# A change to a kernel

A Trainium2 kernel in Tile for eight cores. Each change is traced through the code before it is run; then its result is given, and at the end why.

## The inputs

From the reference program:

~~~python
kernel_name = 'mk_metaformer_d1_conv_nhwc256_r4_6ef7ac'
~~~

The reference program's inputs, by name, type and shape, before any split over the cores:

~~~text
x: bfloat16 [4, 48, 48, 64]
L0_conv_W_qkv: bfloat16 [64, 192]
L0_conv_b_qkv: bfloat16 [192]
L0_conv_W_proj: bfloat16 [64, 64]
L0_conv_b_proj: bfloat16 [64]
L0_ffn_router_w: bfloat16 [8, 64]
L0_ffn_w1: bfloat16 [8, 682, 64]
L0_ffn_w2: bfloat16 [8, 64, 682]
L0_ffn_w3: bfloat16 [8, 682, 64]
~~~

## The kernel

This version passes the check below.

~~~python
import numpy as np
import ml_dtypes
import concourse.bass as bass
from concourse import mybir
F32 = mybir.dt.float32
BF = mybir.dt.bfloat16
F16 = mybir.dt.float16
U16 = mybir.dt.uint16
U32 = mybir.dt.uint32
ALU = mybir.AluOpType
ACT = mybir.ActivationFunctionType
AX = mybir.AxisListType
CAP = 168
HT = 114
NE = 8
CH = (2, 0, 1)
SCALE = 8 ** -0.5
def input_shard_spec():
    return {"x": (("core_a", "core_b"), None, None, None)}
def _consts():
    p = np.arange(128)
    inv = 1.0 / 10000.0 ** (np.arange(2) / 2.0)
    n = np.arange(64)
    d = p % 8
    pos = np.where(d[:, None] < 4, (n // 8)[None, :], (n % 8)[None, :])
    ang = pos * inv[d % 2][:, None]
    f = np.zeros((128, 0), np.float32)
    cols = {}
    def add(store, name, a):
        cols[name] = (store["w"], a.shape[1])
        store["a"].append(a)
        store["w"] += a.shape[1]
    fs = {"a": [], "w": 0}
    add(fs, "cos", np.cos(ang).astype(np.float32))
    add(fs, "sin", np.sin(ang).astype(np.float32))
    h = (p % 64) // 8
    add(fs, "hmask", (h[:, None] == np.arange(8)[None, :]).astype(np.float32))
    add(fs, "eoff", np.tile(CAP * np.arange(8, dtype=np.float32)[None, :], (128, 1)))
    add(fs, "io8", np.tile(1.0 * np.arange(8, dtype=np.float32)[None, :], (128, 1)))
    add(fs, "qmask", (p[:, None] // 16 == np.arange(8)[None, :]).astype(np.float32))
    add(fs, "mhalf", np.full((128, 4), -0.5, np.float32))
    add(fs, "identf", np.eye(128, dtype=np.float32)[:, 0:9])
    bs = {"a": [], "w": 0}
    add(bs, "ident", np.eye(128))
    add(bs, "tri", 1.0 * (p[:, None] < p[None, :]))
    reg = np.where(n // 8 < 4, 0, np.where(n // 8 < 6, 1, 2))
    oh = (np.arange(3)[:, None] == reg[None, :]) * 1.0
    r1 = np.zeros((8, 128))
    r1[:3] = np.tile(oh, (1, 2))
    r2 = np.zeros((8, 512))
    r2[:3] = np.tile(-1e30 * (1 - oh), (1, 8))
    ss = {"a": [], "w": 0}
    add(ss, "noh", -np.kron(np.eye(8), np.ones((1, 64))))
    add(ss, "reg1", r1)
    add(ss, "reg2", r2)
    sa = np.concatenate(ss["a"], 1).astype(ml_dtypes.bfloat16)
    fa = np.concatenate(fs["a"], 1).astype(np.float32)
    ba = np.concatenate(bs["a"], 1).astype(ml_dtypes.bfloat16)
    io = (p[:, None] % 16 == p[None, :] % 16).astype(np.float16)
    return fa, ba, sa, io, cols
def kernel(tc, ins, outs):
    nc = tc.nc
    out = outs[0]
    fa, ba, sa, io, cols = _consts()
    sa_d = nc.inline_tensor(sa, "const_small")
    fa_d = nc.inline_tensor(fa, "const_f32")
    ba_d = nc.inline_tensor(ba, "const_bf16")
    io_d = nc.inline_tensor(io, "const_f16")
    import contextlib
    with contextlib.ExitStack() as es:
        cst = es.enter_context(tc.sbuf_pool(name="cst", bufs=1))
        wk = es.enter_context(tc.sbuf_pool(name="wk", bufs=1))
        ps = es.enter_context(tc.psum_pool(name="ps", bufs=1))
        V, A, G, T = nc.vector, nc.scalar, nc.gpsimd, nc.tensor
        SL = NE * CAP
        x = ins["x"]
        pid = nc.sync.partition_id()
        hh = pid % 2
        xf = x[0].rearrange("h w c -> (h w) c").rearrange("(t a p) c -> a p t c", a=2, p=128)
        xa = cst.tile([128, 9, 64], BF, name="xa")
        nc.sync.dma_start(out=xa[:, 6:9, :], in_=xf[bass.ds(hh, 1), :, 6:9, :].squeeze(0))
        nc.sync.dma_start(out=xa[:, 0:6, :], in_=xf[bass.ds(hh, 1), :, 0:6, :].squeeze(0))
        ba_s = cst.tile([128, ba.shape[1]], BF, name="ba_s")
        A.dma_start(out=ba_s[:], in_=ba_d[:, :])
        fa_s = cst.tile([128, fa.shape[1]], F32, name="fa_s")
        A.dma_start(out=fa_s[:], in_=fa_d[:, :])
        sa_s = cst.tile([8, sa.shape[1]], BF, name="sa_s")
        A.dma_start(out=sa_s[:], in_=sa_d[:, :])
        ones = cst.tile([128, 128], BF, name="ones")
        V.memset(ones[:], 1.0)
        def cf(name):
            o, w = cols[name]
            return fa_s[:, o:o + w]
        def cb(name):
            o, w = cols[name]
            return ba_s[:, o:o + w]
        def cs(name, r):
            o, w = cols[name]
            return sa_s[0:r, o:o + w]
        wqkv = cst.tile([65, 192], BF, name="wqkv")
        G.dma_start(out=wqkv[0:64, :], in_=ins["L0_conv_W_qkv"][:, :])
        G.dma_start(out=wqkv[64:65, :], in_=ins["L0_conv_b_qkv"][:].unsqueeze(0))
        wp = cst.tile([65, 64], BF, name="wp")
        G.dma_start(out=wp[0:64, :], in_=ins["L0_conv_W_proj"][:, :])
        G.dma_start(out=wp[64:65, :], in_=ins["L0_conv_b_proj"][:].unsqueeze(0))
        rw = cst.tile([8, 64], BF, name="rw")
        G.dma_start(out=rw[:], in_=ins["L0_ffn_router_w"][:, :])
        io_s = cst.tile([128, 128], F16, name="io_s")
        G.dma_start(out=io_s[:], in_=io_d[:, :])
        xr2 = x[0].rearrange("(r a) w c -> a r (w c)", a=2)
        xres = cst.tile([128, 3, 3, 64], BF, name="xres")
        for i in CH:
            r0 = 8 * i + 2
            segs = [(0, 8, r0)] if i < 2 else [(0, 6, r0), (6, 8, 0)]
            for (a, b, r) in segs:
                nc.sync.dma_start(
                    out=xres[16 * a:16 * b, i].rearrange("p s c -> p (s c)"),
                    in_=xr2[bass.ds(hh, 1), r:r + b - a, :].squeeze(0).rearrange("r (k d) -> r k d", k=16))
        wT, wtail = [], []
        for nm in ("L0_ffn_w1", "L0_ffn_w3"):
            t = cst.tile([128, 1, 2736], BF, name=f"T{nm}")
            u = cst.tile([128, 1, 16], BF, name=f"U{nm}")
            wf = ins[nm][:, :, :].rearrange("e h c -> (e h c)").rearrange("(r k) -> r k", k=128)
            V.memset(t[:, 0, 2728:2736], 0.0)
            nc.sync.dma_start_transpose(out=t[:, :, 0:2720], in_=wf[0:2720, :])
            nc.sync.dma_start_transpose(out=u[:], in_=wf[2712:2728, :])
            wT.append(t)
            wtail.append(u)
        w2n = cst.tile([128, 4, 684], BF, name="w2n")
        V.memset(w2n[:, :, 682:684], 0.0)
        nc.sync.dma_start(out=w2n[:, :, 0:682], in_=ins["L0_ffn_w2"][:, :, :].rearrange("e c h -> (e c) h").rearrange("(g p) h -> p g h", p=128))
        w2T = cst.tile([HT, 4, 6, 2, 2, 64], BF, name="w2T")
        zz = cst.tile([96, SL // 96 * 128], BF, name="zz")
        G.memset(zz[:], 0.0)
        xd, xg = [], []
        for c in range(3):
            t = tc.dram_tile([SL, 128], BF, name=f"xd{c}")
            nc.sync.dma_start(out=t[:, :].rearrange("(p a) c -> p (a c)", p=96), in_=zz[:])
            xd.append(t)
            xg.append(cst.tile([128, 1, SL], BF, name=f"xg{c}"))
        def prep_w(g):
            for hf in range(2):
                tp = ps.tile([HT, 3, 128], BF, name="w2tp", tag="m0")
                for k in range(3):
                    o = 2 * HT * k + hf
                    T.transpose(tp[:, k, :], w2n[:, g, o:o + 2 * HT - 1:2], cb("ident"))
                A.copy(w2T[:, g, 3 * hf:3 * hf + 3].rearrange("p q e d c -> p (q e) d c"), tp[:].rearrange("p q (e c) -> p (q e) c", e=2).unsqueeze(2).to_broadcast([HT, 6, 2, 64]))
        wr = cst.tile([65, 128], BF, name="wr")
        wv4 = wqkv[:, 0:128].rearrange("p (a b c) -> p a b c", b=2, c=2)
        wr4 = wr[:, :].rearrange("p (a b c) -> p a b c", b=2, c=2)
        V.tensor_scalar(wr4[:, :, 0, :], wv4[:, :, 1, :], -1.0, None, ALU.mult)
        V.tensor_copy(wr4[:, :, 1, :], wv4[:, :, 0, :])
        rwx = cst.tile([9, 64], F32, name="rwx")
        rsum = cst.tile([8, 1], F32, name="rsum")
        rwT = cst.tile([64, 9], F32, name="rwT")
        rhi = cst.tile([65, 9], BF, name="rhi")
        rlo = cst.tile([65, 9], BF, name="rlo")
        wpT = cst.tile([64, 65], F32, name="wpT")
        m2f = cst.tile([65, 9], F32, name="m2f")
        mhi = cst.tile([65, 9], BF, name="mhi")
        mlo = cst.tile([65, 9], BF, name="mlo")
        def prep_router():
            V.memset(rwx[:], 1.0 / 64.0)
            V.tensor_reduce(rsum[:], rw[:], AX.X, ALU.add)
            V.tensor_scalar(rsum[:], rsum[:], -1.0 / 64.0, None, ALU.mult)
            V.tensor_scalar(rwx[0:8, :], rw[:], rsum[:], None, ALU.add)
            rt_ps = ps.tile([64, 9], F32, name="rt_ps", tag="w0")
            T.transpose(rt_ps[:], rwx[:], cf("identf")[0:9, 0:9])
            V.tensor_copy(rwT[:], rt_ps[:])
            V.tensor_copy(rhi[0:64], rwT[:])
            V.tensor_tensor(rlo[0:64], rwT[:], rhi[0:64], ALU.subtract)
            V.memset(rhi[64:65], 0.0)
            V.memset(rlo[64:65], 0.0)
            wpt_ps = ps.tile([64, 66], BF, name="wpt_ps", tag="w1")
            T.transpose(wpt_ps[:, 0:65], wp[:], cb("ident")[0:65, 0:65])
            V.tensor_copy(wpT[:], wpt_ps[:, 0:65])
            m2_ps = ps.tile([65, 9], F32, name="m2_ps", tag="w0")
            T.matmul(m2_ps[:], lhsT=wpT[:], rhs=rwT[:], start=True, stop=True)
            V.tensor_copy(m2f[:], m2_ps[:])
            V.tensor_copy(mhi[:], m2f[:])
            V.tensor_tensor(mlo[:], m2f[:], mhi[:], ALU.subtract)
        xnT, V2, QKbd, atw = [], [], [], []
        for c in range(3):
            t = cst.tile([65, 384], BF, name=f"xnT{c}")
            (G if c else V).memset(t[64:65, :], 1.0)
            xnT.append(t)
            t = cst.tile([128, 3, 2, 4, 2, 9], BF, name=f"V2{c}")
            G.memset(t[:], 0.0)
            V.memset(t[0:64, :, :, :, 0, 8:9], 1.0)
            V.memset(t[64:128, :, :, :, 1, 8:9], 1.0)
            V2.append(t)
            t = cst.tile([128, 3, 128], BF, name=f"QKbd{c}")
            V.memset(t[0:64, :, 64:128], 0.0)
            V.memset(t[64:128, :, 0:64], 0.0)
            QKbd.append(t)
            t = cst.tile([65, 384], BF, name=f"atw{c}")
            (G if c else V).memset(t[64:65, :], 1.0)
            atw.append(t)
        yT = cst.tile([128, 3, NE, CAP], BF, name="yT")
        x2a = cst.tile([128, 3, 3, 64], F32, name="x2a")
        gat = cst.tile([128, 3, 2, 3], F32, name="gat")
        grw = cst.tile([128, 3, 2, 3], F32, name="grw")
        Ma = cst.tile([128, 3, 3, 8], BF, name="Ma")
        spill = {}
        wid = cst.tile([128, 3, 24], U16, name="wid")
        mhalf = cf("mhalf")
        last_exp = []
        cnt = [0]
        def rsqrt(ci, dst, ssq, eps):
            v = wk.tile([128, 3], F32, name=f"rsv{ci}")
            V.tensor_scalar(v[:], ssq, 1.0 / 64.0, eps, ALU.mult, ALU.add)
            with tc.high_priority():
                G.tensor_tensor(dst, v[:], mhalf[:, 0:3], ALU.pow)
        def chunk(ci):
            i = CH[ci]
            nt = lambda shape, dt, name: wk.tile(shape, dt, name=f"{name}{ci}")
            pt = lambda shape, dt, name, tag: ps.tile(shape, dt, name=name, tag=f"{tag}{ci}")
            xt = xa[:, 3 * i:3 * i + 3, :]
            s = nt([128, 3], F32, "ln_s")
            V.tensor_reduce(s[:], xt, AX.X, ALU.add)
            xc = nt([128, 3, 64], F32, "ln_xc")
            V.scalar_tensor_tensor(xc[:], s[:].unsqueeze(2).to_broadcast([128, 3, 64]), -1.0 / 64.0, xt, ALU.mult, ALU.add)
            sq = nt([128, 3, 64], F32, "ln_sq")
            V.tensor_tensor(sq[:], xc[:], xc[:], ALU.mult)
            ssq = nt([128, 3], F32, "ln_ssq")
            V.tensor_reduce(ssq[:], sq[:], AX.X, ALU.add)
            rs = nt([128, 3], F32, "ln_rs")
            rsqrt(ci, rs[:], ssq[:], 1e-6)
            xn = nt([128, 3, 64], BF, "xn")
            V.tensor_tensor(xn[:], xc[:], rs[:].unsqueeze(2).to_broadcast([128, 3, 64]), ALU.mult)
            yield
            tp = pt([64, 384], BF, "tp", "m")
            for j in range(3):
                T.transpose(tp[:, 128 * j:128 * j + 128], xn[:, j, :], cb("ident"))
            XT = xnT[ci]
            A.copy(XT[0:64, :], tp[:])
            XT3 = XT[:].rearrange("p (j t) -> p j t", j=3)
            t1 = nt([128, 6, 64], BF, "rope1")
            t2 = nt([128, 6, 64], BF, "rope2")
            rot = nt([128, 6, 64], BF, "rot")
            for (w, dst, tab, tg) in ((wqkv, t1, "cos", "m"), (wr, t2, "sin", "m")):
                qk = pt([128, 2, 192], F32, "qk", tg)
                for a in range(2):
                    for g in range(2):
                        T.matmul(qk[64 * g:64 * g + 64, a, :], lhsT=w[:, 64 * a:64 * a + 64],
                                 rhs=XT3[:, :, 64 * g:64 * g + 64], start=True, stop=True)
                V.tensor_tensor(dst[:], qk[:].rearrange("p a (j n) -> p (a j) n", j=3), cf(tab).unsqueeze(1).to_broadcast([128, 6, 64]), ALU.mult)
            V.tensor_tensor(rot[:], t1[:], t2[:], ALU.add)
            yield
            bd = QKbd[ci]
            for g in range(2):
                G.tensor_copy(bd[64 * g:64 * g + 64, :, 64 * g:64 * g + 64], rot[64 * g:64 * g + 64, 0:3])
            ex = nt([128, 3, 8, 64], BF, "qkex")
            hm = cf("hmask")
            for h in (7, 0, 1, 2, 6, 3, 4, 5):
                if h >= 6:
                    A.activation(ex[:, :, h, :], rot[:, 3:6], ACT.Copy, scale=hm[:, h:h + 1])
                else:
                    V.tensor_scalar(ex[:, :, h, :], rot[:, 3:6], hm[:, h:h + 1], None, ALU.mult)
            vp = pt([128, 3, 2, 4, 8], F32, "vp", "m")
            wv = wqkv[:, 128:192].rearrange("p (a b d) -> p b a d", b=2, d=8)
            for j in range(3):
                for a in range(2):
                    for b in range(2):
                        T.matmul(vp[64 * b:64 * b + 64, j, a], lhsT=XT3[:, j, 64 * a:64 * a + 64], rhs=wv[:, b], start=True, stop=True)
            v2 = V2[ci]
            for b in range(2):
                A.copy(v2[64 * b:64 * b + 64, :, :, :, b, 0:8].rearrange("p j a h d -> p (j a) h d"), vp[64 * b:64 * b + 64].rearrange("p j a h d -> p (j a) h d"))
            xrp = pt([64, 384], BF, "xrp", "m")
            for q in range(3):
                T.transpose(xrp[:, 128 * q:128 * q + 128], xres[:, i, q, :], cb("ident"))
            xrT = nt([65, 384], BF, "xrT")
            G.memset(xrT[64:65, :], 0.0)
            A.copy(xrT[0:64, :], xrp[:])
            yield
            pv = pt([128, 3, 4, 2, 2, 9], F32, "pv", "m")
            at = nt([128, 3, 4, 2, 8], BF, "at")
            msk = (i == 2)
            for j in range(3):
                S = ps.tile([128, 512], F32, name="S", tag=("w0" if j == 1 else f"s{ci}"))
                cnt[0] += 1
                T.matmul(S[:], lhsT=bd[:, j, :], rhs=ex[:, j].rearrange("p h n -> p (h n)"), start=True, stop=not msk)
                if msk:
                    T.matmul(S[:], lhsT=cs("reg1", 3), rhs=cs("reg2", 3), start=False, stop=True)
                mx = nt([128, 8], BF, "mx")
                V.tensor_reduce(mx[:], S[:].rearrange("p (h n) -> p h n", h=8), AX.X, ALU.max)
                mt = ps.tile([8, 128], BF, name="mt", tag="w1")
                T.transpose(mt[:], mx[:], cb("ident"))
                mT = nt([8, 128], BF, "mT")
                V.tensor_copy(mT[:], mt[:])
                T.matmul(S[:], lhsT=mT[:], rhs=cs("noh", 8), start=False, stop=True, skip_group_check=True)
                Pr = nt([128, 512], BF, f"Pr{j}_")
                last_exp.append(A.activation(Pr[:], S[:], ACT.Exp, scale=SCALE))
                PT = nt([128, 4, 128], BF, f"PT{j}_")
                nc.sync.dma_start_transpose(out=PT[:], in_=Pr[:])
                yield
                for h in range(4):
                    T.matmul(pv[:, j, h].rearrange("p a b d -> p a (b d)"), lhsT=PT[:, h, :], rhs=v2[:, j, :, h].rearrange("p a b d -> p a (b d)"), start=True, stop=True)
            rec = nt([128, 12, 2, 2], F32, "rec")
            pv5 = pv[:].rearrange("p j h a b d -> p (j h) a b d")
            V.reciprocal(rec[:], pv5[:, :, :, :, 8])
            for a in range(2):
                V.tensor_tensor(at[64 * a:64 * a + 64].rearrange("p j h b d -> p (j h) b d"), pv5[64 * a:64 * a + 64, :, a, :, 0:8],
                                rec[64 * a:64 * a + 64, :, a].unsqueeze(3).to_broadcast([64, 12, 2, 8]), ALU.mult)
            atp = pt([64, 3, 2, 64], BF, "atp", "m")
            for j in range(3):
                T.transpose(atp[:, j].rearrange("p g n -> p (g n)"), at[:, j].rearrange("p h b d -> p (h b d)"), cb("ident"))
            AW = atw[ci][0:64, :].rearrange("p (s w) -> p s w", s=8)
            for j in range(3):
                src = atp[:, j].rearrange("p g (s u) -> p g s u", s=8)
                for (u0, u1) in ([(0, 8)] if j < 2 else [(0, 6), (6, 8)]):
                    w0 = (16 * j + 4 + 2 * u0) % 48
                    dst = AW[:, :, w0:w0 + 2 * (u1 - u0)].rearrange("p s (u g) -> p g s u", g=2)
                    A.copy(dst, src[:, :, :, u0:u1])
            yield
            A3 = atw[ci][:].rearrange("p (t s) -> p t s", s=3)
            raw = pt([128, 3, 9], F32, "raw", "m")
            for q in range(3):
                xs = xrT[:, 128 * q:128 * q + 128]
                T.matmul(raw[:, q, :], lhsT=xs, rhs=rhi[:], start=True, stop=False)
                T.matmul(raw[:, q, :], lhsT=xs, rhs=rlo[:], start=False, stop=False)
                T.matmul(raw[:, q, :], lhsT=A3[:, :, q], rhs=mhi[:], start=False, stop=False)
                T.matmul(raw[:, q, :], lhsT=A3[:, :, q], rhs=mlo[:], start=False, stop=True)
            raws = nt([128, 3, 9], F32, "raws")
            V.tensor_copy(raws[:], raw[:])
            pr = pt([128, 3, 64], F32, "pr", "m")
            for q in range(3):
                T.matmul(pr[:, q, :], lhsT=A3[:, :, q], rhs=wp[:], start=True, stop=True)
            x2 = x2a[:, ci]
            V.tensor_tensor(x2, pr[:], xres[:, i], ALU.add)
            xc = nt([128, 3, 64], F32, "ln_xc")
            V.tensor_tensor(xc[:], x2, raws[:, :, 8:9].to_broadcast([128, 3, 64]), ALU.subtract)
            sq = nt([128, 3, 64], F32, "ln_sq")
            A.activation(sq[:], xc[:], ACT.Square)
            ssq = nt([128, 3], F32, "ln_ssq")
            V.tensor_reduce(ssq[:], sq[:], AX.X, ALU.add)
            rs = nt([128, 3], F32, "ln_rs")
            rsqrt(ci, rs[:], ssq[:], 1e-5)
            yield
            B8 = [128, 3, 8]
            t8 = nt([128, 3, 8], F32, "t8")
            e8 = nt([128, 3, 8], U32, "e8")
            for q in range(3):
                V.max(t8[:, q, :], raws[:, q, 0:8])
            for q in range(3):
                V.max_index(e8[:, q, :], t8[:, q, :], raws[:, q, 0:8])
            ef = nt([128, 2, 3], F32, "ef")
            V.tensor_copy(ef[:], e8[:, :, 0:2].rearrange("p q k -> p k q"))
            oh = nt([128, 2, 3, 8], F32, "oh")
            V.tensor_tensor(oh[:].rearrange("p k q e -> p (k q) e"), ef[:].rearrange("p k q -> p (k q)").unsqueeze(2).to_broadcast([128, 6, 8]),
                            cf("io8").unsqueeze(1).to_broadcast([128, 6, 8]), ALU.is_equal)
            M = Ma[:, ci]
            V.tensor_tensor(M, oh[:, 0], oh[:, 1], ALU.add)
            rk = pt([128, 3, 8], F32, "rk", "m")
            for q in range(3):
                T.matmul(rk[:, q, :], lhsT=cb("tri"), rhs=M[:, q, :], start=True, stop=(q == 0))
                for qp in range(q):
                    T.matmul(rk[:, q, :], lhsT=ones[:], rhs=M[:, qp, :], start=False, stop=(qp == q - 1))
            xnd = nt([128, 3, 2, 64], BF, "xnd")
            spill[ci] = (oh, xnd)
            V.tensor_tensor(xnd[:, :, 0, :], xc[:], rs[:].unsqueeze(2).to_broadcast([128, 3, 64]), ALU.mult)
            A.copy(xnd[:, :, 1, :], xnd[:, :, 0, :])
            B28 = [128, 2, 3, 8]
            rks = nt([128, 3, 8], F32, "rks")
            inv = nt([128, 3, 8], F32, "inv")
            V.tensor_scalar(inv[:], rk[:], float(CAP), 65536.0, ALU.is_ge, ALU.mult)
            V.tensor_tensor(rks[:], rk[:], cf("eoff").unsqueeze(1).to_broadcast(B8), ALU.add)
            V.tensor_tensor(rks[:], rks[:], inv[:], ALU.add)
            tt = nt(B28, F32, "tt")
            idr = nt([128, 2, 3], F32, "idr")
            V.tensor_tensor(tt[:], oh[:], rks[:].unsqueeze(1).to_broadcast(B28), ALU.mult)
            V.tensor_reduce(idr[:], tt[:], AX.X, ALU.add)
            iu = nt([128, 2, 3], U32, "iu")
            V.tensor_copy(iu[:], idr[:])
            scs = []
            for q in range(3):
                for k in range(2):
                    sc = G.indirect_dma_start(xd[ci][:, :], bass.IndirectOffsetOnAxis(ap=iu[:, k, q:q + 1], axis=0),
                                              xnd[:, q].rearrange("p a c -> p (a c)"), None, oob_is_err=False)
                    for o in scs:
                        tc.declare_no_dep(sc.ins, o.ins, reason="disjoint rows")
                    scs.append(sc)
            xt_i = nc.sync.dma_start_transpose(out=xg[ci][:], in_=xd[ci][:, :])
            for o in scs:
                tc.add_manual_dep(xt_i.ins, o.ins.name, mybir.DependencyInfo(mybir.DependencyClass.Sync, mybir.DependencyReason.DATA), reason="gather after all scatters")
            yield
            d9 = nt([128, 3, 9], F32, "d9")
            V.tensor_tensor(d9[:, :, 0:8], raws[:, :, 0:8], t8[:, :, 0:1].to_broadcast(B8), ALU.subtract)
            V.tensor_tensor(d9[:, :, 8], t8[:, :, 1], t8[:, :, 0], ALU.subtract)
            V.tensor_tensor(d9[:], d9[:], rs[:].unsqueeze(2).to_broadcast([128, 3, 9]), ALU.mult)
            th = nt([128, 3, 9], F32, "th")
            A.activation(th[:], d9[:], ACT.Tanh, scale=0.5)
            z = nt([128, 3, 9], F32, "z")
            V.tensor_scalar(z[:], th[:], -1.0, 1.0, ALU.mult, ALU.add)
            V.reciprocal(z[:], z[:])
            V.scalar_tensor_tensor(z[:], th[:], 1.0, z[:], ALU.add, ALU.mult)
            Z = nt([128, 3], F32, "Z")
            V.tensor_reduce(Z[:], z[:, :, 0:8], AX.X, ALU.add)
            den = nt([128, 3], F32, "den")
            V.scalar_tensor_tensor(den[:], Z[:], 1e-9, z[:, :, 8], ALU.mult, ALU.add)
            V.tensor_scalar(den[:], den[:], 1.0, None, ALU.add)
            gt = grw[:, ci]
            V.reciprocal(gt[:, 0, :], den[:])
            V.tensor_tensor(gt[:, 1, :], gt[:, 0, :], z[:, :, 8], ALU.mult)
            val = nt([128, 2, 3], F32, "val")
            V.tensor_scalar(val[:], idr[:], 60000.0, None, ALU.is_lt)
            V.tensor_tensor(gat[:, ci], gt, val[:], ALU.mult)
            idx = nt([128, 2, 3], F32, "idx")
            V.tensor_scalar(idx[:], idr[:], float(SL - 1), None, ALU.min)
            D = nt([128, 6, 8], F16, "D")
            V.tensor_tensor(D[:], idx[:].rearrange("p k s -> p (k s)").unsqueeze(2).to_broadcast([128, 6, 8]), cf("qmask").unsqueeze(1).to_broadcast([128, 6, 8]), ALU.mult)
            for k in range(2):
                wps = pt([128, 24], F32, "wps", "m")
                T.matmul(wps[:], lhsT=io_s[:], rhs=D[:, 3 * k:3 * k + 3, :].rearrange("p a b -> p (a b)"), start=True, stop=True)
                V.tensor_copy(wid[64 * k:64 * k + 64, ci, :], wps[64 * k:64 * k + 64, :])
            yield
        def tails():
            for u, t in zip(wtail, wT):
                with tc.issue_after(last_exp[0].ins):
                    A.copy(t[:, 0, 2720:2728], u[:, 0, 8:16])
        HB = [("w0", "w1"), ("s0", "s1"), ("m1", "m2")]
        yps = {}
        def ffn_h(c, e, hf):
            hb = HB[(2 * (NE * c + e) + hf) % 3]
            h1 = ps.tile([HT, 3, CAP], F32, name="h1", tag=hb[0])
            h3 = ps.tile([HT, 3, CAP], F32, name="h3", tag=hb[1])
            lo = 64 * hf
            for m in range(3):
                r = 341 * e + HT * m
                for (hp, w) in ((h1, wT[0]), (h3, wT[1])):
                    T.matmul(hp[:, m, :], lhsT=w[lo:lo + 64, 0, r:r + HT], rhs=xg[c][lo:lo + 64, 0, e * CAP:(e + 1) * CAP], start=True, stop=True)
            hs_t = wk.tile([HT, 3, CAP], BF, name="hsil", bufs=4)
            hh_t = wk.tile([HT, 3, CAP], BF, name="hprod", bufs=4)
            with tc.issue_after(last_exp[-1].ins):
                A.activation(hs_t[:], h1[:], ACT.Silu)
            V.tensor_tensor(hh_t[:], hs_t[:], h3[:], ALU.mult)
            return hh_t
        def ffn_y(c, e, hts):
            if e % 3 == 0:
                yps[c] = ps.tile([128, 3, CAP], F32, name="yp", tag="m0")
            yp = yps[c]
            for q in range(6):
                T.matmul(yp[:, e % 3, :], lhsT=w2T[:, e // 2, q, e % 2].rearrange("p d c -> p (d c)"),
                         rhs=hts[q // 3][:, q % 3, :], start=(q == 0), stop=(q == 5))
            if e % 3 == 2 or e == NE - 1:
                eb = e - e % 3
                A.copy(yT[:, c, eb:e + 1, :], yp[:, 0:e + 1 - eb, :])
        obs = []
        def combine(ci):
            g = wk.tile([128, 384], BF, name="yg", bufs=2)
            G.indirect_copy(g[:], yT[:, ci].rearrange("p e c -> p (e c)"), wid[:, ci, :], True)
            pab = ps.tile([128, 3, 2, 64], F32, name="pab", tag="s2")
            o1 = wk.tile([128, 3, 64], F32, name="o1", bufs=2)
            ob = cst.tile([128, 3, 64], BF, name=f"ob{ci}")
            for q in range(3):
                T.matmul(pab[:, q].rearrange("p k c -> p (k c)"), lhsT=g[:, 128 * q:128 * q + 128], rhs=cb("ident"), start=True, stop=True)
            for q in range(3):
                V.scalar_tensor_tensor(o1[:, q, :], pab[:, q, 0], gat[:, ci, 0, q:q + 1], x2a[:, ci, q, :], ALU.mult, ALU.add)
            for q in range(3):
                V.scalar_tensor_tensor(ob[:, q, :], pab[:, q, 1], gat[:, ci, 1, q:q + 1], o1[:, q, :], ALU.mult, ALU.add)
            obs.append(ob)
        def spill_flag():
            ct = ps.tile([1, 24], F32, name="ct", tag="w0")
            for q in range(3):
                T.matmul(ct[:].rearrange("p (c e) -> p c e", c=3), lhsT=ones[:, 0:1], rhs=Ma[:, :, q, :], start=(q == 0), stop=(q == 2))
            cm = cst.tile([1, 1], F32, name="cm")
            V.tensor_reduce(cm[:], ct[:], AX.X, ALU.max)
            ci_ = cst.tile([1, 1], mybir.dt.int32, name="cmi")
            V.tensor_copy(ci_[:], cm[:])
            return ci_
        def spill_fix():
            for ci in range(3):
                oh, xnd = spill[ci]
                sx = wk.tile([128, 384], BF, name="sx")
                sp = ps.tile([128, 384], BF, name="spx", tag="w0")
                for q in range(3):
                    T.transpose(sp[:, 128 * q:128 * q + 128], xnd[:, q].rearrange("p a c -> p (a c)"), cb("ident"))
                A.copy(sx[:], sp[:])
                dg = wk.tile([128, 2, 3], F32, name="sdg")
                V.tensor_tensor(dg[:], grw[:, ci], gat[:, ci], ALU.subtract)
                go = wk.tile([128, 2, 3, 8], F32, name="sgo")
                V.tensor_tensor(go[:], oh[:], dg[:].unsqueeze(3).to_broadcast([128, 2, 3, 8]), ALU.mult)
                V.tensor_tensor(go[:, 0], go[:, 0], go[:, 1], ALU.add)
                for e in range(NE):
                    hp = []
                    for m in range(6):
                        lo = 64 * (m // 3)
                        r = 341 * e + HT * (m % 3)
                        pr2 = []
                        for t, w in enumerate(wT):
                            h = ps.tile([HT, 384], F32, name=f"sh{t}", tag=HB[m % 3][t])
                            T.matmul(h[:], lhsT=w[lo:lo + 64, 0, r:r + HT], rhs=sx[lo:lo + 64, :], start=True, stop=True)
                            pr2.append(h)
                        u = wk.tile([HT, 384], BF, name="shs", bufs=2)
                        A.activation(u[:], pr2[0][:], ACT.Silu)
                        v = wk.tile([HT, 384], BF, name="shp", bufs=6)
                        V.tensor_tensor(v[:], u[:], pr2[1][:], ALU.mult)
                        hp.append(v)
                    y = ps.tile([128, 3, 64], F32, name="sy", tag="m0")
                    for q in range(3):
                        for m in range(6):
                            T.matmul(y[:, q], lhsT=hp[m][:, 128 * q:128 * q + 128], rhs=w2T[:, e // 2, m, e % 2, 0], start=(m == 0), stop=(m == 5))
                    for q in range(3):
                        V.scalar_tensor_tensor(x2a[:, ci, q], y[:, q], go[:, 0, q, e:e + 1], x2a[:, ci, q], ALU.mult, ALU.add)
        gens = [chunk(ci) for ci in range(3)]
        NS = 12
        SK = 12
        for t in range(NS + 2 * SK):
            if t == 2 * SK:
                tails()
                for g in range(4):
                    prep_w(g)
            for ci in range(3):
                if 0 <= t - SK * ci < NS:
                    next(gens[ci], None)
            if t == 1:
                prep_router()
        seq = [(c, e) for c in range(3) for e in range(NE)]
        halves = [(c, e, hf) for (c, e) in seq for hf in range(2)]
        done = {}
        nh = 0
        cmi = spill_flag()
        over = nc.values_load(cmi[0:1, 0:1], min_val=0, max_val=384)
        state = [0]
        def ffn(ks):
            with tc.manual_schedule(engines={mybir.EngineType.PE}):
                for k in ks:
                    c, e = seq[k]
                    while state[0] < min(len(halves), 2 * k + 4):
                        h = halves[state[0]]
                        done[h] = ffn_h(*h)
                        state[0] += 1
                    ffn_y(c, e, [done[(c, e, 0)], done[(c, e, 1)]])
                    if c > 0 and e == 2:
                        combine(c - 1)
        KIF = NE
        ffn(range(KIF))
        with tc.If(over > CAP):
            spill_fix()
        ffn(range(KIF, 3 * NE))
        with tc.manual_schedule(engines={mybir.EngineType.PE}):
            combine(2)
        every = [cst.tile([128, 8, 192], BF, name=f"ev{c}") for c in range(3)]
        with tc.collective(replica_groups=[list(range(8))], shared_outs=[e[:] for e in every], sems=3) as cc:
            for c in range(3):
                cc.remote_dma_broadcast_einops(every[c][:], obs[c][:].rearrange("p s c -> p (s c)"), remote_sem=cc.sems[c], repeat="R p f -> S p R f")
            for c in range(3):
                cc.wait_inc(cc.sems[c], 16, acquire=[every[c][:]])
        q = 0
        for c in range(3):
            i = CH[c]
            for r in range(8):
                b, h_ = r // 2, r % 2
                segs = [(0, 8)] if i < 2 else [(0, 6), (6, 8)]
                for (a0, a1) in segs:
                    h0 = (16 * i + 4 + h_ + 2 * a0) % 48
                    dst = out[b, h0:h0 + 2 * (a1 - a0) - 1:2, :, :].rearrange("h w c -> h (w c)").rearrange("h (k d) -> h k d", k=16)
                    eng = nc.sync if c < 2 else (nc.sync, nc.scalar, nc.gpsimd)[q % 3]
                    q += 1
                    eng.dma_start(out=dst, in_=every[c][16 * a0:16 * a1, r, :])
~~~

## The check

Each version is built for the chip and then run in the instruction-level simulator with its race detector on. The run must end, and the outputs must be finite and agree with the reference within bounds. A version can fail by a data race, a semaphore race, a deadlock, NaN or inf, wrong values, a read of memory that it has not written, or a refusal by the build. The simulator fills memory that was never written with NaN and refuses most reads of bytes that still belong to an earlier tile. Tile gives a tile its slot at its first write; tiles of one tag take their slots in the order in which the code first writes them, while other ready work may be reordered; a deadlock over slots is found when the kernel is built.

## Change 1, to the kernel above

~~~diff
--- before.py
+++ after.py
@@ -129,7 +129,7 @@
         w2n = cst.tile([128, 4, 684], BF, name="w2n")
         V.memset(w2n[:, :, 682:684], 0.0)
         nc.sync.dma_start(out=w2n[:, :, 0:682], in_=ins["L0_ffn_w2"][:, :, :].rearrange("e c h -> (e c) h").rearrange("(g p) h -> p g h", p=128))
-        w2T = cst.tile([HT, 4, 6, 2, 2, 64], BF, name="w2T")
+        w2T = cst.tile([HT, 6, 2, NE, 64], BF, name="w2T")
         zz = cst.tile([96, SL // 96 * 128], BF, name="zz")
         G.memset(zz[:], 0.0)
         xd, xg = [], []
@@ -144,7 +144,7 @@
                 for k in range(3):
                     o = 2 * HT * k + hf
                     T.transpose(tp[:, k, :], w2n[:, g, o:o + 2 * HT - 1:2], cb("ident"))
-                A.copy(w2T[:, g, 3 * hf:3 * hf + 3].rearrange("p q e d c -> p (q e) d c"), tp[:].rearrange("p q (e c) -> p (q e) c", e=2).unsqueeze(2).to_broadcast([HT, 6, 2, 64]))
+                A.copy(w2T[:, 3 * hf:3 * hf + 3, :, 2 * g:2 * g + 2, :].rearrange("p q d e c -> p q d (e c)"), tp[:].unsqueeze(2).to_broadcast([HT, 3, 2, 128]))
         wr = cst.tile([65, 128], BF, name="wr")
         wv4 = wqkv[:, 0:128].rearrange("p (a b c) -> p a b c", b=2, c=2)
         wr4 = wr[:, :].rearrange("p (a b c) -> p a b c", b=2, c=2)
@@ -201,7 +201,8 @@
         gat = cst.tile([128, 3, 2, 3], F32, name="gat")
         grw = cst.tile([128, 3, 2, 3], F32, name="grw")
         Ma = cst.tile([128, 3, 3, 8], BF, name="Ma")
-        spill = {}
+        oha = cst.tile([128, 3, 2, 3, 8], F32, name="oha")
+        xnda = cst.tile([128, 3, 3, 2, 64], BF, name="xnda")
         wid = cst.tile([128, 3, 24], U16, name="wid")
         mhalf = cf("mhalf")
         last_exp = []
@@ -346,8 +347,8 @@
                 V.max_index(e8[:, q, :], t8[:, q, :], raws[:, q, 0:8])
             ef = nt([128, 2, 3], F32, "ef")
             V.tensor_copy(ef[:], e8[:, :, 0:2].rearrange("p q k -> p k q"))
-            oh = nt([128, 2, 3, 8], F32, "oh")
-            V.tensor_tensor(oh[:].rearrange("p k q e -> p (k q) e"), ef[:].rearrange("p k q -> p (k q)").unsqueeze(2).to_broadcast([128, 6, 8]),
+            oh = oha[:, ci]
+            V.tensor_tensor(oh.rearrange("p k q e -> p (k q) e"), ef[:].rearrange("p k q -> p (k q)").unsqueeze(2).to_broadcast([128, 6, 8]),
                             cf("io8").unsqueeze(1).to_broadcast([128, 6, 8]), ALU.is_equal)
             M = Ma[:, ci]
             V.tensor_tensor(M, oh[:, 0], oh[:, 1], ALU.add)
@@ -356,8 +357,7 @@
                 T.matmul(rk[:, q, :], lhsT=cb("tri"), rhs=M[:, q, :], start=True, stop=(q == 0))
                 for qp in range(q):
                     T.matmul(rk[:, q, :], lhsT=ones[:], rhs=M[:, qp, :], start=False, stop=(qp == q - 1))
-            xnd = nt([128, 3, 2, 64], BF, "xnd")
-            spill[ci] = (oh, xnd)
+            xnd = xnda[:, ci]
             V.tensor_tensor(xnd[:, :, 0, :], xc[:], rs[:].unsqueeze(2).to_broadcast([128, 3, 64]), ALU.mult)
             A.copy(xnd[:, :, 1, :], xnd[:, :, 0, :])
             B28 = [128, 2, 3, 8]
@@ -368,7 +368,7 @@
             V.tensor_tensor(rks[:], rks[:], inv[:], ALU.add)
             tt = nt(B28, F32, "tt")
             idr = nt([128, 2, 3], F32, "idr")
-            V.tensor_tensor(tt[:], oh[:], rks[:].unsqueeze(1).to_broadcast(B28), ALU.mult)
+            V.tensor_tensor(tt[:], oh, rks[:].unsqueeze(1).to_broadcast(B28), ALU.mult)
             V.tensor_reduce(idr[:], tt[:], AX.X, ALU.add)
             iu = nt([128, 2, 3], U32, "iu")
             V.tensor_copy(iu[:], idr[:])
@@ -440,7 +440,7 @@
                 yps[c] = ps.tile([128, 3, CAP], F32, name="yp", tag="m0")
             yp = yps[c]
             for q in range(6):
-                T.matmul(yp[:, e % 3, :], lhsT=w2T[:, e // 2, q, e % 2].rearrange("p d c -> p (d c)"),
+                T.matmul(yp[:, e % 3, :], lhsT=w2T[:, q, :, e, :],
                          rhs=hts[q // 3][:, q % 3, :], start=(q == 0), stop=(q == 5))
             if e % 3 == 2 or e == NE - 1:
                 eb = e - e % 3
@@ -469,19 +469,19 @@
             V.tensor_copy(ci_[:], cm[:])
             return ci_
         def spill_fix():
-            for ci in range(3):
-                oh, xnd = spill[ci]
-                sx = wk.tile([128, 384], BF, name="sx")
+            sx = cst.tile([128, 384], BF, name="sx")
+            go = cst.tile([128, 2, 3, 8], F32, name="sgo")
+            dg = cst.tile([128, 2, 3], F32, name="sdg")
+            with tc.For_i(0, 3) as ci:
+                xnd = xnda[:, bass.ds(ci, 1)].squeeze(1)
                 sp = ps.tile([128, 384], BF, name="spx", tag="w0")
                 for q in range(3):
                     T.transpose(sp[:, 128 * q:128 * q + 128], xnd[:, q].rearrange("p a c -> p (a c)"), cb("ident"))
                 A.copy(sx[:], sp[:])
-                dg = wk.tile([128, 2, 3], F32, name="sdg")
-                V.tensor_tensor(dg[:], grw[:, ci], gat[:, ci], ALU.subtract)
-                go = wk.tile([128, 2, 3, 8], F32, name="sgo")
-                V.tensor_tensor(go[:], oh[:], dg[:].unsqueeze(3).to_broadcast([128, 2, 3, 8]), ALU.mult)
+                V.tensor_tensor(dg[:], grw[:, bass.ds(ci, 1)].squeeze(1), gat[:, bass.ds(ci, 1)].squeeze(1), ALU.subtract)
+                V.tensor_tensor(go[:], oha[:, bass.ds(ci, 1)].squeeze(1), dg[:].unsqueeze(3).to_broadcast([128, 2, 3, 8]), ALU.mult)
                 V.tensor_tensor(go[:, 0], go[:, 0], go[:, 1], ALU.add)
-                for e in range(NE):
+                with tc.For_i(0, NE) as e:
                     hp = []
                     for m in range(6):
                         lo = 64 * (m // 3)
@@ -489,7 +489,7 @@
                         pr2 = []
                         for t, w in enumerate(wT):
                             h = ps.tile([HT, 384], F32, name=f"sh{t}", tag=HB[m % 3][t])
-                            T.matmul(h[:], lhsT=w[lo:lo + 64, 0, r:r + HT], rhs=sx[lo:lo + 64, :], start=True, stop=True)
+                            T.matmul(h[:], lhsT=w[lo:lo + 64, 0, bass.ds(r, HT)], rhs=sx[lo:lo + 64, :], start=True, stop=True)
                             pr2.append(h)
                         u = wk.tile([HT, 384], BF, name="shs", bufs=2)
                         A.activation(u[:], pr2[0][:], ACT.Silu)
@@ -499,9 +499,11 @@
                     y = ps.tile([128, 3, 64], F32, name="sy", tag="m0")
                     for q in range(3):
                         for m in range(6):
-                            T.matmul(y[:, q], lhsT=hp[m][:, 128 * q:128 * q + 128], rhs=w2T[:, e // 2, m, e % 2, 0], start=(m == 0), stop=(m == 5))
-                    for q in range(3):
-                        V.scalar_tensor_tensor(x2a[:, ci, q], y[:, q], go[:, 0, q, e:e + 1], x2a[:, ci, q], ALU.mult, ALU.add)
+                            T.matmul(y[:, q], lhsT=hp[m][:, 128 * q:128 * q + 128], rhs=w2T[:, m, 0, bass.ds(e, 1), :].squeeze(1), start=(m == 0), stop=(m == 5))
+                    x2 = x2a[:, bass.ds(ci, 1)].squeeze(1)
+                    t3 = wk.tile([128, 3, 64], F32, name="st3")
+                    V.tensor_tensor(t3[:], y[:], go[:, 0, :, bass.ds(e, 1)].to_broadcast([128, 3, 64]), ALU.mult)
+                    V.tensor_tensor(x2, x2, t3[:], ALU.add)
         gens = [chunk(ci) for ci in range(3)]
         NS = 12
         SK = 12
~~~

### Trace

1. The diff, in order.
- `w2T` goes from `[HT, 4, 6, 2, 2, 64]` to `[HT, 6, 2, NE, 64]`.
- The `A.copy` in `prep_w` writes the new layout from PSUM tag `m0`.
- `spill` gives way to `oha` and `xnda` in `cst`; `oh` and `xnd` become slices of them.
- `ffn_y` takes `lhsT=w2T[:, q, :, e, :]`.
- `spill_fix` moves `sx`, `go`, `dg` to `cst`, and turns the `ci` and `e` loops into nested `tc.For_i` with `bass.ds` indices on `xnda`, `grw`, `gat`, `oha`, `wT`, `w2T`, `go`, `x2a`.
- The final update becomes two `tensor_tensor` through a new tile `st3`.

2. The `w2T` write. For g=0, hf=0 the destination `w2T[:, 0:3, :, 0:2, :].rearrange("p q d e c -> p q d (e c)")` merges e (step 64) with c (64 long, step 1), which is contiguous, giving `[114, 3, 2, 128]`. The source is `tp[:].unsqueeze(2)`, `[114, 3, 1, 128]`, broadcast to the same shape. Column 0..127 of `tp` is the partition of `w2n[:, g]`, that is row 128g+p of `(e c)`: expert 2g + p//64, channel p%64. In the destination, the merged index 64 lands on e=2g+1, c=0. For g=3, hf=1 it writes q 3..5 and e 6..7. The eight copies cover 6·2·8·64 = 6144 elements, the old 4·6·2·2·64. All bytes are written, each at the right expert.

3. The `w2T` read in `ffn_y`. `w2T[:, q, :, e, :]` is `[114, 2, 64]` with steps 512 and 1. For e=5, q=4 it gives d=0 then d=1 copies of expert 5's 64 channels, the same 128 stationary columns as before. Is a stationary operand with two free dims legal? An operand is a start address and step/count pairs; the Trainium skill's SBUF page describes that 4-D layout, with later dims as element steps in the partition. Step 512 fits the 16-bit field. The code already hands matmul a moving operand with two free dims (`XT3[:, :, ...]`, `[65, 3, 64]`) for a flat 192-column output, so matching there goes by element count. For the stationary side no printed line shows it, nor one that forbids it. The fast weight load page asks for 128 columns and a column step in int16 range; its treatment of a two-dim column pattern is not stated. A small residual risk remains on the build.

4. `oha`. `oh = oha[:, ci]` is `[128, 2, 3, 8]`. `oh.rearrange("p k q e -> p (k q) e")` merges contiguous dims. `V.tensor_tensor(M, oh[:, 0], oh[:, 1], ALU.add)` indexes the slice properly, and `tt` now takes `oh` without brackets. Every `ci` in 0..2 is written before `spill_fix` is traced, so no NaN is left in it.

5. `xnda`. `xnda[:, ci]` is `[128, 3, 2, 64]`; `xnd[:, :, 0, :]` is written by V, `[:, :, 1, :]` by A, and the indirect DMA reads `xnd[:, q].rearrange("p a c -> p (a c)")`, 128 contiguous elements. Could chunk 1's writes run into chunk 0's scatter? The slices are disjoint in bytes: 768 per chunk at offsets 0, 768, 1536. Tile orders any pair it sees as overlapping, and with no overlap between these SBUF slices no order is needed here.

6. Space. `oha` is 576 bytes against three old tiles of 192; `xnda` 2304 against three of 768; `w2T` is equal; `sx`, `go`, `dg` only change pool. `st3` adds 768. The growth is small.

7. The loop bounds and indices. Outer ci = 0, 1, 2: `xnda[:, bass.ds(ci, 1)].squeeze(1)` is `[128, 3, 2, 64]`, and `grw`, `gat` give `[128, 2, 3]`, matching `dg`; `oha` gives `[128, 2, 3, 8]`, matching `go`. Inner e: r = 341e + 114(m%3). For e=0, m=0 it is 0..113; for e=4, m=4 it is 1478..1591; for e=7, m=5 it is 2615..2728, inside 2736. Element 2728 lies in the zeroed tail, as with the static index. `w2T[:, m, 0, bass.ds(e, 1), :].squeeze(1)` is `[114, 64]`, matching `y[:, q]`.

8. Slots in the inner body. m=0..5 uses `w0/w1`, `s0/s1`, `m1/m2`, then the same again. The m=3 `sh0` reuses `w0` once the m=0 activation has read it. `shp` has bufs=6 for six live tiles, read by y's matmuls; `shs` has 2, each consumed by its multiply. `spx` on `w0` is freed by the copy into `sx` before the inner loop. Could a tile from before the `If` hold one of these tags? `ffn(range(8))` ends with state 18, whose h1/h3 are all consumed by Silu and multiply, and e=7 evacuates `yp` from `m0`. The `hsil` and `hprod` slots in flight are other tags. No cycle.

9. Loop-carried hazards. `sx`, `go`, `dg` are single-buffered and rewritten on each outer trip, while PE and V read `sx` and `go` in the inner loop. The back edge is a drain with all-engine barriers, so trip 1's writes follow trip 0's reads. `x2a` accumulates on V from one e to the next across the same barrier. `t3` is written and read within one body; the V-to-V dependence takes a Tile wait.

10. The new update. `go[:, 0, :, bass.ds(e, 1)]` is `[128, 3, 1]`, broadcast to `[128, 3, 64]`. `V.tensor_tensor(t3[:], y[:], ...)` has one PSUM input, legal by the PSUM page. The three groups in y's bank run one after another: q=1's first matmul clears bits but not data, so q=0's finished sums stand. The arithmetic equals the old fused form up to rounding.

11. A loop within `tc.If`. `over` comes from `nc.values_load`, so all engines take the same branch and meet at the barriers together. The branch is taken only when an expert exceeds 168 of 384 tokens, where the mean is 96. If it is skipped, the loops matter only to the build. How the builder settles semaphores for a loop inside a conditional is not printed.

12. Weighing. Layout, indices, initialisation, slots and loop order all close. The riskiest new access is `lhsT=w2T[:, q, :, e, :]`, run on every path; its pattern fits the encoding and its bytes are the old ones by step 2. The residual is a build refusal over that operand or over loops nested in the conditional. The forecast is a pass.

Verdict before the run: it passes the check (chance of passing: 80 in 100).

### Result

The version was refused by the build.

~~~text
AssertionError: matmul: the stationary operand (lhsT) lowers to [[6144, 114], [512, 2], [1, 64]], which must be a [K, M] pattern with exactly one free dimension (got 3 dims including the partition dim); slice or rearrange lhsT so its free dims merge (the compiler back end: "RHS AP can only have one free dimension")
~~~

## Trying a fix

The message refuses the stationary operand of `ffn_y`: 114 partitions at row step 6144, then [512, 2] for `d` and [1, 64] for `c`. In `[HT, 6, 2, NE, 64]` the two copies of one expert stand NE·64 = 512 elements apart, so `w2T[:, q, :, e, :]` cannot merge into 128 columns of step 1, and `lhsT` takes one free dimension. The changed `w2T` declaration sets this off; step 3 left the operand open as a risk. A repair can put `d` directly outside `c` and still keep `e` a single axis for `bass.ds`. `[HT, 6, NE, 2, 64]` does both. Its fill is one copy per `d`, which needs three free dims, as before.

~~~diff
--- before.py
+++ after.py
@@ -130,5 +130,5 @@
         V.memset(w2n[:, :, 682:684], 0.0)
         nc.sync.dma_start(out=w2n[:, :, 0:682], in_=ins["L0_ffn_w2"][:, :, :].rearrange("e c h -> (e c) h").rearrange("(g p) h -> p g h", p=128))
-        w2T = cst.tile([HT, 6, 2, NE, 64], BF, name="w2T")
+        w2T = cst.tile([HT, 6, NE, 2, 64], BF, name="w2T")
         zz = cst.tile([96, SL // 96 * 128], BF, name="zz")
         G.memset(zz[:], 0.0)
@@ -145,5 +145,6 @@
                     o = 2 * HT * k + hf
                     T.transpose(tp[:, k, :], w2n[:, g, o:o + 2 * HT - 1:2], cb("ident"))
-                A.copy(w2T[:, 3 * hf:3 * hf + 3, :, 2 * g:2 * g + 2, :].rearrange("p q d e c -> p q d (e c)"), tp[:].unsqueeze(2).to_broadcast([HT, 3, 2, 128]))
+                for d in range(2):
+                    A.copy(w2T[:, 3 * hf:3 * hf + 3, 2 * g:2 * g + 2, d, :], tp[:].rearrange("p q (e c) -> p q e c", e=2))
         wr = cst.tile([65, 128], BF, name="wr")
         wv4 = wqkv[:, 0:128].rearrange("p (a b c) -> p a b c", b=2, c=2)
@@ -441,5 +442,5 @@
             yp = yps[c]
             for q in range(6):
-                T.matmul(yp[:, e % 3, :], lhsT=w2T[:, q, :, e, :],
+                T.matmul(yp[:, e % 3, :], lhsT=w2T[:, q, e].rearrange("p d c -> p (d c)"),
                          rhs=hts[q // 3][:, q % 3, :], start=(q == 0), stop=(q == 5))
             if e % 3 == 2 or e == NE - 1:
@@ -500,5 +501,5 @@
                     for q in range(3):
                         for m in range(6):
-                            T.matmul(y[:, q], lhsT=hp[m][:, 128 * q:128 * q + 128], rhs=w2T[:, m, 0, bass.ds(e, 1), :].squeeze(1), start=(m == 0), stop=(m == 5))
+                            T.matmul(y[:, q], lhsT=hp[m][:, 128 * q:128 * q + 128], rhs=w2T[:, m, bass.ds(e, 1), 0, :].squeeze(1), start=(m == 0), stop=(m == 5))
                     x2 = x2a[:, bass.ds(ci, 1)].squeeze(1)
                     t3 = wk.tile([128, 3, 64], F32, name="st3")
~~~

With steps 64 and 1 over counts 2 and 64, the operand merges to [1, 128]. Sixteen copies of 3·2·64 elements fill all 6144 per partition, so nothing stays unwritten, and the tile keeps its size. The spill read still takes copy 0 of one expert. What remains was hidden by the refusal: the nested loops in the conditional, the register-held start in the `lhsT` slice of `wT`, and the dynamic slices on `x2a` and `go`. Those carry most of the risk. Chance of passing: 77 in 100.

The patched version was refused by the build.

~~~text
   AssertionError: matmul with a register-addressed operand needs every operand at partition 0; lhsT starts at partition 64
~~~

### A second try, on top of the first

The first fault is gone: tracing now passes the operand of `ffn_y` and stops in `spill_fix`, at a fault that the refusal hid. The change made `e` a loop register, so `w[lo:lo + 64, 0, bass.ds(r, HT)]` is register-addressed; for m = 3, 4, 5, `lo` is 64, where such a matmul needs every operand at partition 0. The static slice it replaced had no register. A repair has to give these matmuls a fixed address while `e` stays dynamic. Once per `e`, a VectorE copy over all 128 partitions, starting at partition 0, moves columns 341e to 341e + 341 of each `wT` into a tile; `lo` and `HT * (m % 3)` then slice it statically, partitions unmoved. The `w2T` matmul also has a register, but its operands and output start at partition 0.

~~~diff
--- before.py
+++ after.py
@@ -484,12 +484,17 @@
                 V.tensor_tensor(go[:, 0], go[:, 0], go[:, 1], ALU.add)
                 with tc.For_i(0, NE) as e:
+                    sw = []
+                    for t, w in enumerate(wT):
+                        ws = wk.tile([128, 3 * HT], BF, name=f"sw{t}")
+                        V.tensor_copy(ws[:], w[:, 0, bass.ds(341 * e, 3 * HT)])
+                        sw.append(ws)
                     hp = []
                     for m in range(6):
                         lo = 64 * (m // 3)
-                        r = 341 * e + HT * (m % 3)
+                        r = HT * (m % 3)
                         pr2 = []
-                        for t, w in enumerate(wT):
+                        for t, w in enumerate(sw):
                             h = ps.tile([HT, 384], F32, name=f"sh{t}", tag=HB[m % 3][t])
-                            T.matmul(h[:], lhsT=w[lo:lo + 64, 0, bass.ds(r, HT)], rhs=sx[lo:lo + 64, :], start=True, stop=True)
+                            T.matmul(h[:], lhsT=w[lo:lo + 64, r:r + HT], rhs=sx[lo:lo + 64, :], start=True, stop=True)
                             pr2.append(h)
                         u = wk.tile([HT, 384], BF, name="shs", bufs=2)
~~~

No matmul with a register then starts at partition 64. The copy covers 342 columns; for e = 7 it ends at column 2728, inside 2736, and for smaller e column 341 meets the zero rows of `w2T` as before. Two tiles of 684 bytes per partition are added, and the back edge orders their rewriting. The remaining risk is in what has not been built yet: the later dynamic slices of `go` and `x2a`, and the nested loops inside the conditional. Chance of passing: 77 in 100.

The patched version passed the check.

The run confirms that the patched version builds and passes the check; it was not run on a chip. The patch cures both faults. The second try said that a repair has to give these matmuls a fixed address; that is one way, since the second message also admits a register where every operand starts at partition 0. The loops stay rolled, at the price of two VectorE copies per expert, which the `h` matmuls must await, and a second fill copy per half in `prep_w`; no message shows that this split was needed. No output shows whether `over > CAP` held, so the spill arithmetic may be untested.

## Why change 1 failed

Two rules of the build decide the case, each printed in its message: a stationary operand has one free dimension, and a matmul with a register-addressed operand has all its operands at partition 0. Both calls are traced whether or not the spill branch would be taken. The original kernel was protected by its order `[HT, 4, 6, 2, 2, 64]`, where d and c were adjacent, and by unrolled loops, in which `e` was a plain number and the slices at `lo` = 64 had fixed addresses.

On a chip. The build refuses this version, so no program exists and nothing reaches a chip.

The trace in hindsight. Step 3 found the right operand and the right steps, and asked whether it is legal. It then leaned on the 4-D access-pattern layout and on a moving operand, `XT3[:, :, 64 * g:64 * g + 64]`; it admitted that no printed line shows a stationary operand of that form, yet counted this as only a small residual risk. The general encoding does not show that LDWEIGHTS takes such a pattern.

The code held a hint: the replaced line was `.rearrange("p d c -> p (d c)")`, which folded the stationary columns into one dim, while the new slice drops it because 512 is not 64. The first message prints the exact rule; the Trainium skill's TensorE page gives the fast weight load as 4 chunks of 32 columns with one step between elements, which suggests a single column step. Step 3 also misstated that page's limit as a column step in int16 range: the column step is bounded to -1,023 to 1,024 elements, and it is the step between chunks, 32 times as large, that must fit int16.

Step 7 worked out the columns of the dynamic slice for m = 4 and m = 5 and stayed inside 2736, but never set beside them the start partition, 64 for both. A register had entered an operand that does not start at partition 0, and the trace did not ask whether a matmul takes that. The second message prints the rule.

Step 12 named the `ffn_y` access as the riskiest, yet said its pattern "fits the encoding" and forecast a pass. Its other fear, loops nested in the conditional, did not come true: the patched version builds with them. Its claim that the indices all close was false, and its residual risk left out the register-addressed `lhsT` at partition 64.

To carry over. When a change reorders a tile that serves as `lhsT`, compute the steps of the sliced stationary operand and check that its free dims merge into one; a two-dim moving operand elsewhere in the kernel is no evidence for the stationary side. When a change turns a loop index into a register, check also the start partition of every operand of each matmul that it addresses.
